# A change to a kernel

A Trainium2 kernel in raw Bass. Each change is traced through the code before it is run; then its result is given, and at the end why.

## The inputs

From the reference program:

~~~python
kernel_name = 'mk_decoder_preln_d1_seqx_r2_84d666'
~~~

The reference program's inputs, by name, type and shape:

~~~text
x: float32 [16, 100, 512]
ctx_1024: float32 [16, 722, 512]
L0_attn_WQ: float32 [512, 2048]
L0_attn_bQ: float32 [2048]
L0_attn_WK: float32 [512, 512]
L0_attn_bK: float32 [512]
L0_attn_WV: float32 [512, 2048]
L0_attn_bV: float32 [2048]
L0_attn_WO: float32 [512, 512]
L0_attn_bO: float32 [512]
L0_attn_sink_scalars: float32 [64]
L0_attn_v_nulls: float32 [64, 32]
L0_xattn_Wq: float32 [512, 512]
L0_xattn_bq: float32 [512]
L0_xattn_Wk: float32 [512, 512]
L0_xattn_bk: float32 [512]
L0_xattn_Wv: float32 [512, 512]
L0_xattn_bv: float32 [512]
L0_xattn_Wo: float32 [512, 512]
L0_xattn_bo: float32 [512]
L0_ffn_w_freq_real: float32 [512, 512]
L0_ffn_w_freq_imag: float32 [512, 512]
L0_ffn_bias: float32 [512]
~~~

## The kernel

This version passes the check below. Parts that the changes do not touch are left out, as marked.

~~~python
from contextlib import ExitStack
import numpy as np
import concourse.bass as bass
import concourse.mybir as mybir
F32 = mybir.dt.float32
F32R = mybir.dt.float32r
ALU = mybir.AluOpType
ACT = mybir.ActivationFunctionType
AX = mybir.AxisListType
B, T, D, KV = 16, 100, 512, 722
DH, NH, NBR = 32, 16, 4
CC = D // 128
BRANCHES = [(16, 0), (128, 16), (128, 0), (256, 144)]
LIVE = [br for br, (high, low) in enumerate(BRANCHES) if low < T]
NL = len(LIVE)
# ... lines 16 to 19 left out
RMS_EPS = float(np.finfo(np.float32).eps)
REMOVED = -3.0e38
class At:
    def __init__(self, const, reg=None, factor=1):
        self.const, self.reg, self.factor = const, reg, factor
    def next(self, n=1):
        return At(self.const + n, self.reg, self.factor)
    def count(self, per, k):
        n = self.const * per + k
        return n if self.reg is None else self.reg * (self.factor * per) + n
def need(eng, sem, value):
    if not isinstance(value, int) or value > 0:
        eng.wait_ge(sem, value)
def settle(eng):
    eng.nop(nofuse=True)
class Order:
    def __init__(self, eng, sem):
        self.eng, self.sem, self.n = eng, sem, 0
    def mark(self, ins):
        ins.then_inc(self.sem, 1)
        self.n += 1
        return self.n
    def after(self, n):
        self.eng.wait_ge(self.sem, n)
    def finish(self):
        if self.n:
            self.eng.wait_ge(self.sem, self.n)
            self.eng.sem_clear(self.sem)
# ... lines 48 to 52 left out
def row_stats(dve, order, x, stats, mv, done):
    order.after(order.mark(dve.bn_stats(stats, x)))
    order.after(order.mark(dve.bn_aggr(mv, stats)))
    dve.tensor_scalar(mv[:, 1:2], mv[:, 1:2], LN_EPS, None, ALU.add).then_inc(done, 1)
def spectral_program(nc, A, M):
    FOLDS = ("pp", "mp", "pm", "mm")
    even, pairs, odd = slice(0, D // 2 + 1), slice(1, D // 2), slice(D // 2 + 1, D)
    with ExitStack() as ctx:
        sb = lambda n, s, d=F32: ctx.enter_context(nc.sbuf_tensor("sp_" + n, s, d))
        sem = lambda n: ctx.enter_context(nc.semaphore("sp_" + n))
        W = {n: sb("W" + n, [128, CC, D]) for n in FOLDS}
        Y = W["pp"]
        G, X = sb("G", [128, CC, D]), sb("X", [128, CC, D])
# ... lines 66 to 72 left out
        def _(sp):
            sp.dma_start(signs[:, :, :, :], A["fold_signs"]).then_inc(signs_in, 16)
            for c in range(CC):
                rows = slice(128 * c, 128 * c + 128)
                for n in FOLDS:
                    sp.dma_start(W[n][:, c, :], A["W" + n][rows, :]).then_inc(loaded[c], 16)
                sp.dma_start(G[:, c, :], A["dft"][rows, :]).then_inc(loaded[c], 16)
# ... lines 80 to 114 left out
        def _(act):
            for c in range(CC):
                act.wait_ge(x_mm, c + 1)
                act.activation(X[:, c, :], acc[:, c, :], ACT.Copy).then_inc(x_ready, 1)
# ... lines 119 to 121 left out
def self_program(nc, A, x1_dram, y3_dram):
    NQ = NL * D
    NQK = NQ + D
    QB = NQK // D
    HEADS = NQK // DH
    QC = NQK // 128
# ... lines 128 to 131 left out
    with ExitStack() as ctx:
        sb = lambda n, s, d=F32: ctx.enter_context(nc.sbuf_tensor("sa_" + n, s, d))
        ps = lambda n, s: ctx.enter_context(nc.psum_tensor("sa_" + n, s, F32))
        sem = lambda n: ctx.enter_context(nc.semaphore("sa_" + n))
        heads = lambda t, n: t.rearrange("p (h d) -> p h d", h=n)
# ... lines 137 to 141 left out
        bias_qk, bias_o = sb("bias_qk", [T, NQK]), sb("bias_o", [T, D])
        bv3, vn3, es3, k3, r3, cb = (sb(n, [128, CC]) for n in ("bv3", "vn3", "es3", "k3", "r3", "cb"))
        bvl = sb("bvl", [128, NL, CC])
        xin, xn, xres, x1 = (sb(n, [T, D]) for n in ("xin", "xn", "xres", "x1"))
# ... lines 146 to 149 left out
        qk, rq, ss = sb("qk", [T, NQK]), sb("rq", [T, NQK]), sb("ss", [T, HEADS])
        minus_half, step = sb("minus_half", [T, HEADS]), sb("step", [1, 1])
        tmp = sb("tmp", [T, HEADS * DH // 2])
        qkTh, qkTl = sb("qkTh", [128, QC, T], F32R), sb("qkTl", [128, QC, T], F32R)
        E = sb("E", [128, NH, NL, T])
# ... lines 155 to 158 left out
        pp, pq = ps("pp", [128, 2, 512]), ps("pq", [128, 4, 512])
        pt, pw = ps("pt", [128, 512]), ps("pw", [128, 512])
        x_in, xres_in, x1_out = sem("x_in"), sem("xres_in"), sem("x1_out")
# ... lines 162 to 166 left out
        xn_ready, y3_ready, y3_mm, y3_out = (sem(n) for n in ("xn_ready", "y3_ready", "y3_mm", "y3_out"))
        var_ready, rstd_ready, ss_ready, norm_ready = (sem(n) for n in ("var_ready", "rstd_ready", "ss_ready", "norm_ready"))
        xT_mm, xT_hi, xT_copy, xT_lo, sum_ready = (sem(n) for n in ("xT_mm", "xT_hi", "xT_copy", "xT_lo", "sum_ready"))
        v3_mm, out3_ready = sem("v3_mm"), sem("out3_ready")
        qk_mm, qk_ready, sq_ready, roped = sem("qk_mm"), sem("qk_ready"), sem("sq_ready"), sem("roped")
        v_mm, v_ready = sem("v_mm"), sem("v_ready")
        hT_mm, hT_hi, hT_lo = sem("hT_mm"), sem("hT_hi"), sem("hT_lo")
        s_mm, e_ready, masked = sem("s_mm"), sem("e_ready"), sem("masked")
# ... lines 175 to 181 left out
        stage = [E[:, :, :, :].rearrange("p h n q -> p (h n q)")[:, piece(u)] for u in range(RING)]
        sinks0, tanh0, exp0 = (qk[0:1, 64 * n:64 * n + NH * NL] for n in range(3))
        SETUP = [
            (WO[:, :, :], A["WO"].rearrange("(c p) o -> p c o", p=128)),
            (ident[:, :], A["ident"]), (cos[:, :], A["cos"]), (sin[:, :], A["sin"]),
            (bias_qk[:, 0:NQ], A["bQ"][0:1, 0:NQ].broadcast_to((T, NQ))),
            (bias_qk[:, NQ:NQK], A["bK"][0:1, :].broadcast_to((T, D))),
            (bias_o[:, :], A["bO"][0:1, :].broadcast_to((T, D))),
            (bv3[:, :], A["bV_cols"][:, NL * CC:]),
            (vn3[:, :], A["v_nulls_cols"][:, NL * CC:]),
            (es3[:, :], A["sinks_cols"][:, NL * CC:]),
            (sinks0, A["sinks"][0:1, 0:NL * NH]),
            (rq[0:1, 0:NQ], A["v_nulls"][0:1, 0:NQ]),
            (qk[0:1, D:D + NQ], A["bV"][0:1, 0:NQ]),
# ... lines 196 to 202 stand in the diff
            at = DH * k + c
            return ident[DH * k:DH * k + DH, at:at + 1].broadcast_to((DH, DH))
# ... lines 205 to 217 stand in the diff
        @block.sync
        def _(sp):
            for u, (w, cols, _, _, c, _) in enumerate(UNITS):
                if u >= RING:
# ... lines 222 to 231 stand in the diff
                    sp.wait_ge(x1_ready, b.count(1, 0))
                    sp.dma_start(batch_of(x1_dram, b, -1), x1[:, :]).then_inc(x1_out, 16)
            each_batch(sp, body)
            sp.wait_ge(y3_ready, 1)
            sp.dma_start(y3_dram, xn[0:B, :]).then_inc(y3_out, 16)
            sp.wait_ge(x1_out, 16 * B)
            sp.wait_ge(y3_out, 16)
        @block.gpsimd
        def _(pool):
            for t, a in SETUP:
                pool.dma_start(t, a).then_inc(setup_in, 16)
            pool.wait_ge(null_weights, 1)
            pool.dma_start(E[T:T + 1, :, :, :].rearrange("p h n q -> p (h n q)"),
                           E[0:1, :, :, :].rearrange("p h n q -> p (h n q)")).then_inc(null_in, 16)
            pool.wait_ge(null_values, 1)
            pool.dma_start(V[T:T + 1, :, :].rearrange("p n d -> p (n d)"),
                           V[0:1, :, :].rearrange("p n d -> p (n d)")).then_inc(null_in, 16)
            order = Order(pool, pool_order)
# ... lines 250 to 281 stand in the diff
        def _(act):
            for u, (_, _, high, _, c, to) in enumerate(UNITS):
                act.wait_ge(staged[u % RING], 16 * (u // RING + 1))
                act.activation(high[:, c, to], stage[u % RING], ACT.Copy).then_inc(hi_made, 1)
            act.wait_ge(setup_in, 16 * len(SETUP))
            act.activation(tanh0, sinks0, ACT.Tanh).then_inc(sink_steps, 1)
            act.activation(r3[:, :], es3[:, :], ACT.Tanh).then_inc(sink_steps, 1)
            act.wait_ge(sink_steps, 2)
            act.activation(exp0, tanh0, ACT.Exp).then_inc(sink_steps, 1)
            act.activation(es3[:, :], r3[:, :], ACT.Exp).then_inc(sink_steps, 1)
            act.wait_ge(sink_steps, 4)
            act.wait_ge(lo_made, len(UNITS))
            for br in range(NL):
# ... lines 295 to 301 stand in the diff
                    act.activation(V[0:T, br, :], pp[0:T, v_bank(br), :], ACT.Copy).then_inc(v_ready, 1)
                if cur:
                    need(act, num_mm, b.count(HK, 0))
                    if not prev:
                        act.wait_ge(null_in, 32)
                    value(0)
                    value(1)
                if prev:
                    need(act, y_mm, b.count(1, -1))
# ... lines 311 to 319 stand in the diff
                                       ACT.Copy).then_inc(hT_hi, 1)
                    if nxt and g == 1:
                        act.wait_ge(xT_mm, bn.count(1, 1))
                        act.activation(xTh[:, :, :], heads(pt[:, 0:CC * T], CC), ACT.Copy).then_inc(xT_hi, 1)
                for g in range(QB + 1):
                    if cur and g < NH // 4:
                        for h in range(4 * g, 4 * g + 4):
                            act.wait_ge(s_mm, b.count(NH, h + 1))
                            act.activation(E[0:T, h, :, :], heads(pq[0:T, h % 4, 0:NL * T], NL), ACT.Exp).then_inc(e_ready, 1)
                    if nxt and g:
                        n = g - 1
                        if n == 0:
                            need(act, hT_mm, bn.count(QC // 4, 0))
                        act.wait_ge(qk_ready, bn.count(QB, g))
                        act.activation(rq[:, D * n:D * n + D], qk[:, D * n:D * n + D], ACT.Square).then_inc(sq_ready, 1)
            each_batch(act, body)
        @block.vector
        def _(dve):
            for u, (_, _, high, low, c, to) in enumerate(UNITS):
                dve.wait_ge(hi_made, u + 1)
                dve.tensor_tensor(low[:, c, to], stage[u % RING], high[:, c, to].bitcast(F32),
                                  ALU.subtract).then_inc(lo_made, 1)
            order = Order(dve, dve_order)
            then = lambda ins: order.after(order.mark(ins))
            dve.wait_ge(setup_in, 16 * len(SETUP))
            dve.tensor_tensor(V[0:1, :, :].rearrange("p n d -> p (n d)"), rq[0:1, 0:NQ], qk[0:1, D:D + NQ],
                              ALU.subtract).then_inc(null_values, 1)
            then(dve.memset(pick[:, 0:64 + CAP], 0.0))
            order.mark(dve.memset(pick[:, DH - 1:DH], float(NBR)))
            order.mark(dve.memset(pick[:, 64:65], float(NBR)))
            dve.memset(pick[:, 64 + CAP:64 + DH], float(NBR)).then_inc(pick_ready, 1)
            then(dve.tensor_tensor(cb[:, :], bvl[:, 0, :], bvl[:, 1, :], ALU.add))
            then(dve.tensor_tensor(cb[:, :], cb[:, :], bvl[:, 2, :], ALU.add))
            then(dve.tensor_scalar(cb[:, :], cb[:, :], 1.0 / NBR, None, ALU.mult))
            dve.wait_ge(sink_steps, 4)
            then(dve.tensor_tensor(k3[:, :], es3[:, :], vn3[:, :], ALU.mult))
            then(dve.scalar_tensor_tensor(k3[:, :], bv3[:, :], float(T), k3[:, :], ALU.mult, ALU.add))
            then(dve.tensor_scalar(r3[:, :], es3[:, :], float(T), float(NBR), ALU.add, ALU.mult))
            then(dve.reciprocal(r3[:, :], r3[:, :]))
            order.finish()
            half = DH // 2
# ... lines 361 to 367 stand in the diff
                    even, odd = q[:, :, 0:DH:2], q[:, :, 1:DH:2]
                    first, second = r[:, :, 0:half], r[:, :, half:DH]
                    dve.wait_ge(norm_ready, bn.count(QB, n + 1))
                    then(dve.tensor_tensor(q, q, ss[:, NH * n:NH * n + NH].unsqueeze(2).broadcast_to((T, NH, DH)), ALU.mult))
                    order.mark(dve.tensor_tensor(ta, odd, sin3, ALU.mult))
                    whole = order.mark(dve.tensor_tensor(first, even, cos3, ALU.mult))
                    order.mark(dve.tensor_tensor(tb, odd, cos3, ALU.mult))
                    turned = order.mark(dve.tensor_tensor(second, even, sin3, ALU.mult))
                    order.after(whole)
                    order.mark(dve.tensor_tensor(first, first, ta, ALU.subtract))
# ... lines 378 to 390 stand in the diff
                        dve.wait_ge(rb_ready, b.count(NL, n + 1 - NL))
                        dve.tensor_tensor(rb[:, n, :], pq[:, n, 0:CC * T], rb[:, n, :], ALU.mult).then_inc(num_used, 1)
                    dve.wait_ge(num_used, b.count(NL, 2 - NL))
                    order.mark(dve.tensor_tensor(rb[:, 0, :], rb[:, 0, :], rb[:, 1, :], ALU.add))
                    dve.wait_ge(num_used, b.count(NL, 0))
# ... lines 396 to 405 stand in the diff
                    dve.wait_ge(xT_copy, bn.count(1, 1))
                    dve.tensor_tensor(xTl[:, :, :], xT[:, :, :], xTh[:, :, :].bitcast(F32), ALU.subtract).then_inc(xT_lo, 1)
                if prev:
                    need(dve, x1_out, b.count(16, -16))
                    dve.wait_ge(xres_in, b.count(16, 0))
                    dve.wait_ge(y_mm, b.count(1, 0))
                    dve.tensor_tensor(x1[:, :], pw[0:T, :], xres[:, :], ALU.add).then_inc(x1_ready, 1)
                if not (cur or nxt):
                    dve.wait_ge(y3_mm, 1)
                    dve.tensor_tensor(xn[0:B, :], pp[0:B, 0, :], bias_o[0:B, :], ALU.add).then_inc(y3_ready, 1)
# ... lines 416 to 436 stand in the diff
                    then(dve.tensor_tensor(out3[:, :, :], pw[:, 0:CC * B].rearrange("p (c b) -> p c b", c=CC),
                                           each(k3), ALU.add))
                    then(dve.tensor_tensor(out3[:, :, :], out3[:, :, :], each(r3), ALU.mult))
                    dve.tensor_tensor(out3[:, :, :], out3[:, :, :], each(cb), ALU.add).then_inc(out3_ready, 1)
# ... lines 441 to 446 stand in the diff
        def _(pe):
            pe.wait_ge(lo_made, CC * QB)
            def value(br):
                for c in range(CC):
                    if br < SV:
                        last = split3(pe, pp[0:T, v_bank(br), :], xTh[:, c, :], xTl[:, c, :],
                                      WvH[:, c, piece(br)], WvL[:, c, piece(br)], c == 0, c == CC - 1)
                    else:
# ... lines 455 to 468 stand in the diff
                    last.then_inc(hT_mm, 1)
                if prev:
                    pe.wait_ge(rden_ready, b.count(1, 0))
                    if not cur:
                        pe.wait_ge(out3_ready, 1)
                    settle(pe)
                    for n in range(NL):
                        for g in range(CC):
                            for k in range(HK):
                                rows = slice(DH * k, DH * k + DH)
                                last = pe.matmul(rb_bank[n][rows, T * g:T * g + T], spread(NL * g + n, k),
                                                 rden[rows, :], start=True, stop=True)
# ... lines 481 to 489 stand in the diff
                    need(pe, rb_ready, b.count(NL, 0))
                    for c in range(CC):
                        last = pe.transpose(pt[:, T * c:T * c + T], xn[:, 128 * c:128 * c + 128], ident[0:T, 0:T])
                    last.then_inc(xT_mm, 1)
                if cur:
                    turn(2)
                    turn(3)
                if prev:
                    pe.wait_ge(rb_ready, b.count(NL, 0))
                    pe.wait_ge(ctx_ready, b.count(1, 0))
                    for c in range(CC):
                        last = pe.matmul(pw[0:T, :], ctxT[:, c, :], WO[:, c, :], start=c == 0, stop=c == CC - 1)
                    last.then_inc(y_mm, 1)
                if not (cur or nxt):
                    pe.wait_ge(out3_ready, 1)
                    pe.wait_ge(v_ready, NL * B)
                    for c in range(CC):
                        last = pe.matmul(pp[0:B, 0, :], out3[:, c, :], WO[:, c, :], start=c == 0, stop=c == CC - 1)
                    last.then_inc(y3_mm, 1)
                if cur:
                    pe.wait_ge(hT_lo, b.count(QC // 4, QC // 4))
                for n in range(QB):
                    if cur:
                        for h in range(4 * n, 4 * n + 4):
                            if h < 4:
                                need(pe, num_used, b.count(NL, 0))
                            else:
                                pe.wait_ge(e_ready, b.count(NH, h - 3))
                            rows, g = slice(DH * (h % 4), DH * (h % 4) + DH), h // 4
                            q = lambda t: t[rows, g:NL * 4:4, :]
# ... lines 520 to 522 left out
                    if nxt:
                        if n == 0:
                            pe.wait_ge(xT_lo, bn.count(1, 1))
                        if n >= 2:
                            pe.wait_ge(qk_ready, bn.count(QB, n - 1))
# ... lines 528 to 531 left out
                        last.then_inc(qk_mm, 1)
                if cur and not nxt:
                    pe.wait_ge(sum_ready, B)
# ... lines 535 to 541 left out
                if nxt:
                    if not cur:
                        pe.wait_ge(lo_made, len(UNITS))
                    for br in range(SV):
                        pe.wait_ge(qk_ready, bn.count(QB, QB - 1 + br))
                        value(br)
                if cur:
                    pe.wait_ge(v_ready, b.count(NL, NL))
                    pe.wait_ge(masked, b.count(1, 1))
# ... lines 551 to 588 left out
def cross_program(nc, A, M, x1_dram, y3_dram, out_dram):
    NT = 13
    STEPS = [[Tile(i) for i in range(NT)][2 * s:2 * s + 2] for s in range(7)]
# ... lines 592 to 603 left out
    with ExitStack() as ctx:
        sb = lambda n, s, d=F32: ctx.enter_context(nc.sbuf_tensor("ca_" + n, s, d))
        ps = lambda n, s: ctx.enter_context(nc.psum_tensor("ca_" + n, s, F32))
        sem = lambda n: ctx.enter_context(nc.semaphore("ca_" + n))
# ... lines 608 to 614 left out
        minus_half, minus_one = sb("minus_half", [T, 1]), sb("minus_one", [128, 1])
# ... lines 616 to 625 left out
        W = [sb(f"W{r}", [128, KV]) for r in range(RING)]
# ... lines 627 to 631 left out
        xin, xn, x2 = (sb(n, [T, D]) for n in ("xin", "xn", "x2"))
# ... lines 633 to 643 left out
        ctx_in, x_in, x2_free = sem("ctx_in"), sem("x_in"), sem("x2_free")
# ... lines 645 to 653 left out
        s_mm, s_ready, shift_ready, e_ready = sem("s_mm"), sem("s_ready"), sem("shift_ready"), sem("e_ready")
# ... lines 655 to 686 left out
        def batch_of(dram, b, n):
            i = b.const + n if b.reg is None else b.reg * b.factor + (b.const + n)
            return dram[bass.ds(i, 1)].rearrange("o t d -> (o t) d")
        def tiles_at(s, b, par, tiles, prev, nxt):
            nb, np_ = b.next(1), 1 - par
            pb = b.next(-1)
            cur = [(b, par, t) for t in STEPS[s]] if tiles else []
# ... lines 694 to 706 left out
        def parts_done(b, t, before=False):
# ... lines 708 to 718 left out
        def _(sp):
            for t, a in SETUP:
                sp.dma_start(t, a).then_inc(setup_in, 16)
            for u, (w, _, _, c) in enumerate(WSPLIT):
                sp.dma_start(W[u % 4][:, 0:D] if u < 4 else S[u % 4][:, 0:D], w[128 * c:128 * c + 128, :]).then_inc(w_in, 16)
            def load_context(b, half, pieces=(0, 1)):
                k0, kn = HALVES[half]
                i = b.const + 1 if b.reg is None else b.reg * b.factor + (b.const + 1)
                for piece in pieces:
# ... lines 728 to 730 left out
                    sp.dma_start(raw[:, :, 0:kn], src.rearrange("o (c p) k -> p (o c) k", p=128)).then_inc(ctx_in, 16)
            def body(b, par, tiles, prev, nxt):
                if nxt:
                    if not tiles:
                        load_context(b, 0, (0,))
                    need(sp, xn1_ready, b.count(1, 1))
                    if not tiles:
                        sp.wait_ge(x1_whole, 16 * B)
                    sp.dma_start(xin[:, :], batch_of(x1_dram, b, 1)).then_inc(x_in, 16)
                    load_context(b, 0, (0, 1) if tiles else (1,))
                if prev:
                    sp.wait_ge(x2_free, b.count(16, 0))
                    sp.dma_start(x2[:, :], batch_of(x1_dram, b, -1)).then_inc(xb_in, 16)
                if nxt:
                    load_context(b, 1)
            sp.sem_inc(x2_free, 16)
            each_batch(sp, body)
            sp.wait_ge(x2_free, 16 * B + 16)
        @block.gpsimd
        def _(pool):
            for i in range(B):
                pool.dma_start(x1_dram[i], y3_dram[i:i + 1, :].broadcast_to((T, D)),
                               accum_op=ALU.add).then_inc(x1_whole, 16)
# ... lines 754 to 759 left out
            def key_low(bn, pn, n):
# ... lines 761 to 764 left out
                pool.tensor_tensor(KL[pn][:, g, k0:k0 + kn], K32[:, 0:kn],
                                   KH[pn][:, g, k0:k0 + kn].bitcast(F32), ALU.subtract).then_inc(k_lo, 1)
            def context_low(bn, piece):
# ... lines 768 to 771 left out
                pool.tensor_tensor(cL[:, cs, 0:kn], raw[:, :, 0:kn], cH[:, cs, 0:kn].bitcast(F32),
                                   ALU.subtract).then_inc(ctx_lo, 1)
            def shifts(tb, tp, t):
# ... lines 775 to 777 left out
                pool.tensor_scalar(shift[rows, r:r + 1], top[r][rows, 0:1], -SCALE, None,
                                   ALU.mult).then_inc(shift_ready, 1)
            def weights(tb, tp, t):
                r, rows = ring(t, tp), slice(0, t.rows)
                pool.wait_ge(e_ready, tb.count(NT, t.i + 1))
                pool.wait_ge(f_ready, tb.count(NT, t.i + 1))
                k = slot(t)
                pool.tensor_tensor(S[k][rows, :], S[k][rows, :], W[r][rows, :], ALU.subtract).then_inc(p_ready, 1)
            def inverse(tb, tp, t):
# ... lines 787 to 790 left out
                pool.tensor_tensor(rZ[rows, k:k + 1], Z[rows, r:r + 1], minus_one[rows, :], ALU.pow).then_inc(rz_ready, 1)
            def place_output(tb, tp, t):
# ... lines 793 to 798 left out
                pool.tensor_tensor(ctxT[:, n, :], NR[:, 0, :], NR[:, 1, :], ALU.mult).then_inc(ot_ready, 1)
            def query_low(bn):
                pool.drain()
                for h in range(4):
# ... lines 803 to 805 left out
                    pool.tensor_tensor(QL[rows, :, cols], qT[rows, :, :], QH[rows, :, cols].bitcast(F32),
                                       ALU.subtract).then_inc(q_lo, 1)
                pool.wait_ge(q_hi, bn.count(5, 5))
                pool.wait_ge(q_lo, bn.count(5, 4))
                pool.tensor_tensor(chunks(RL[3 * DH:128, :], 4)[:, :, 0:REST], qT[3 * DH:128, :, T - REST:T],
                                   chunks(RH[3 * DH:128, :], 4)[:, :, 0:REST].bitcast(F32),
                                   ALU.subtract).then_inc(q_lo, 1)
                pool.wait_ge(q_lo, bn.count(5, 5))
            def body(b, par, tiles, prev, nxt):
                bn, pn = b.next(), 1 - par
                for s in range(7):
                    cur, last, old, coming = tiles_at(s, b, par, tiles, prev, nxt)
                    first, second = (slices(s, part, b, par, tiles, nxt) for part in range(2))
                    for x in last:
                        weights(*x)
                    for x in last:
                        inverse(*x)
                    for x in cur:
                        shifts(*x)
                    if s == 0 and nxt:
                        pool.wait_ge(var1_ready, bn.count(1, 1))
                        pool.tensor_tensor(rstd[:, :], mv[:, 1:2], minus_half[:, :], ALU.pow).then_inc(rstd1_ready, 1)
                    if s == 3 and prev:
                        pool.wait_ge(var2_ready, b.count(1, 0))
                        pool.tensor_tensor(rstd[:, :], mv[:, 1:2], minus_half[:, :], ALU.pow).then_inc(rstd2_ready, 1)
                    if s in (1, 4) and nxt:
                        context_low(bn, 2 * (s // 3) + 1)
                    if s == 4 and prev:
                        pool.wait_ge(xn2_ready, b.count(1, 0))
                        pool.tensor_tensor(x2[:, :], x2[:, :], bias_f[:, :], ALU.add).then_inc(x2f_ready, 1)
                    if s == 5 and nxt:
                        query_low(bn)
                    for x in first + second:
                        if SLICES[x[2]][1] == "K":
                            key_low(*x)
                    for x in old:
                        place_output(*x)
                    if s in (0, 3) and nxt:
                        context_low(bn, 2 * (s // 3))
                    if s == 1 and prev:
                        pool.wait_ge(bias_ready, 1)
                        pool.wait_ge(xb_in, b.count(16, 0))
                        pool.tensor_tensor(x2[:, :], x2[:, :], bias_o[:, :], ALU.add).then_inc(xb_ready, 1)
                order.finish()
            each_batch(pool, body)
        @block.tensor
        def _(pe):
# ... lines 853 to 939 left out
            def body(b, par, tiles, prev, nxt):
                bn = b.next()
                for s in range(7):
                    cur, last, old, coming = tiles_at(s, b, par, tiles, prev, nxt)
                    if old:
                        weights_T(*old[0])
                    if coming:
                        score(*coming[0])
                    for x in slices(s, 0, b, par, tiles, nxt):
                        project(*x)
                    if old:
                        values(*old[0])
                    if s == 5 and prev:
                        pe.wait_ge(x2T_ready, b.count(1, 0))
                        for c in range(CC):
                            ins = pe.matmul(pX[0:T, :], xT[:, c, :], M[:, c, :], start=c == 0, stop=c == CC - 1)
                        ins.then_inc(f_mm, 1)
                    if s == 1 and nxt:
                        pe.wait_ge(xn1_ready, bn.count(1, 1))
                        transposed(xn, x1T_mm)
                    if len(old) > 1:
                        weights_T(*old[1])
                    if len(coming) > 1:
                        score(*coming[1])
                    if s == 2 and prev:
                        if nxt:
                            pe.wait_ge(q_ready, bn.count(CC, CC))
                        pe.wait_ge(ot_ready, b.count(GROUPS, 0))
                        for c in range(CC):
                            ins = pe.matmul(pX[0:T, :], ctxT[:, c, :], WoT[:, c, :], start=c == 0, stop=c == CC - 1)
                        ins.then_inc(y_mm, 1)
                    for x in slices(s, 1, b, par, tiles, nxt):
                        project(*x)
                    if s == 1 and nxt:
                        pe.wait_ge(x1T_ready, bn.count(1, 1))
                        for o in range(CC):
                            for c in range(CC):
                                ins = pe.matmul(pX[:, T * o:T * o + T], WqT[:, c, 128 * o:128 * o + 128], xT[:, c, :],
                                                start=c == 0, stop=c == CC - 1)
                        ins.then_inc(q_mm, 1)
                    if s == 4 and prev:
                        pe.wait_ge(xn2_ready, b.count(1, 0))
                        transposed(xn, x2T_mm)
                    if len(old) > 1:
                        values(*old[1])
            each_batch(pe, body)
        @block.scalar
        def _(act):
# ... lines 988 to 1024 left out
            def exps(tb, tp, t):
# ... lines 1026 to 1028 left out
                act.activation(S[slot(t)][rows, :], S[slot(t)][rows, :], ACT.Exp, bias=shift[rows, r:r + 1],
                               scale=SCALE).then_inc(e_ready, 1)
# ... lines 1031 to 1051 left out
            def body(b, par, tiles, prev, nxt):
                bn, pn = b.next(), 1 - par
                for s in range(7):
                    cur, last, old, coming = tiles_at(s, b, par, tiles, prev, nxt)
# ... lines 1056 to 1105 left out
        def _(dve):
# ... lines 1107 to 1116 left out
            def body(b, par, tiles, prev, nxt):
                bn, pb = b.next(), b.next(-1)
                for s in range(7):
                    cur, last, old, coming = tiles_at(s, b, par, tiles, prev, nxt)
# ... lines 1121 to 1128 left out
                    for k in range(TOPK // 8):
# ... lines 1130 to 1138 left out
                        for tb, tp, t in cur:
# ... lines 1140 to 1149 left out
                            ins = dve.match_replace(W[r][rows, :], eight, W[r][rows, :], REMOVED)
# ... lines 1151 to 1185 left out
def program(nc, A, out):
# ... lines 1187 to 1189 left out
    with nc.sbuf_tensor("spectral_M", [128, CC, D], F32) as M:
        spectral_program(nc, A, M)
        cross_program(nc, A, M, x1_dram, y3_dram, out)
def kernel(**inputs):
# ... lines 1194 to 1214 left out
    rope = np.arange(T)[:, None] * freq[None, :]
# ... lines 1216 to 1234 left out
    A = {k: nc.dram_tensor("in_" + k, v.shape, F32, kind="ExternalInput").ap() for k, v in arrays.items()}
# ... lines 1236 to 1239 left out
~~~

## The check

Each version is built for the chip and then run in the instruction-level simulator with its race detector on. The run must end, and the outputs must be finite and agree with the reference within bounds. A version can fail by a data race, a semaphore race, a deadlock, NaN or inf, wrong values, a read of memory that it has not written, or a refusal by the build. The simulator fills memory that was never written with NaN and refuses most reads of bytes that still belong to an earlier tile.

## Change 1, to the kernel above

~~~diff
--- before.py
+++ after.py
@@ -196,7 +196,7 @@
         ]
         SETUP += [(bvl[:, n, :], A["bV_cols"][:, CC * n:CC * n + CC]) for n in range(NL)]
         SETUP += [(Wv[:, c, :], A["WV"][128 * c:128 * c + 128, SV * D:]) for c in range(CC)]
-        v_bank, qk_bank, hT_bank = (lambda br: br % 2), (lambda n: n % 2), (lambda g: (g + 1) % 2)
+        v_bank, qk_bank, hT_bank = (lambda br: br % 2), (lambda n: n % 2), (lambda g: (1, 1, 0, 1)[g])
         def picker(c):
             return pick[:, 64:64 + DH] if c == 0 else pick[:, DH - 1 - c:2 * DH - 1 - c]
         def spread(c, k):
@@ -205,13 +205,15 @@
         rb_bank = [pq[:, 3, T:T + CC * T], pt[:, 0:CC * T], pw[:, 0:CC * T]]
         block = ctx.enter_context(nc.Block())
         def each_batch(eng, body):
-            body(At(-1), cur=False, prev=False, nxt=True)
-            body(At(0), cur=True, prev=False, nxt=True)
-            body(At(1), cur=True, prev=True, nxt=True)
-            with eng.Fori(2, B - 1) as i:
-                body(At(0, i), cur=True, prev=True, nxt=True)
-            body(At(B - 1), cur=True, prev=True, nxt=False)
-            body(At(B), cur=False, prev=True, nxt=False)
+            body(At(-2), cur=False, prev=False, nxt=False, far=True)
+            body(At(-1), cur=False, prev=False, nxt=True, far=True)
+            body(At(0), cur=True, prev=False, nxt=True, far=True)
+            body(At(1), cur=True, prev=True, nxt=True, far=True)
+            with eng.Fori(2, B - 2) as i:
+                body(At(0, i), cur=True, prev=True, nxt=True, far=True)
+            body(At(B - 2), cur=True, prev=True, nxt=True, far=False)
+            body(At(B - 1), cur=True, prev=True, nxt=False, far=False)
+            body(At(B), cur=False, prev=True, nxt=False, far=False)
         def batch_of(dram, b, n):
             i = b.const + n if b.reg is None else b.reg + (b.const + n)
             return dram[bass.ds(i, 1)].rearrange("o t d -> (o t) d")
@@ -222,10 +224,10 @@
                     sp.wait_ge(hi_made, u - RING + 1)
                     sp.wait_ge(lo_made, u - RING + 1)
                 sp.dma_start(stage[u % RING], w[128 * c:128 * c + 128, cols]).then_inc(staged[u % RING], 16)
-            def body(b, cur, prev, nxt):
-                if nxt:
-                    need(sp, xn_ready, b.count(1, 1))
-                    sp.dma_start(xin[:, :], batch_of(A["x"], b, 1)).then_inc(x_in, 16)
+            def body(b, cur, prev, nxt, far):
+                if far:
+                    need(sp, xn_ready, b.count(1, 2))
+                    sp.dma_start(xin[:, :], batch_of(A["x"], b, 2)).then_inc(x_in, 16)
                 if prev:
                     need(sp, x1_ready, b.count(1, -1))
                     sp.dma_start(xres[:, :], batch_of(A["x"], b, -1)).then_inc(xres_in, 16)
@@ -250,32 +252,42 @@
             order.mark(pool.memset(minus_half[:, :], -0.5))
             order.finish()
             one = pool.to_reg(1.0)
-            def body(b, cur, prev, nxt):
+            def body(b, cur, prev, nxt, far):
                 bn = b.next()
+                def mask(g):
+                    pool.wait_ge(e_ready, b.count(NH, 4 * g + 4))
+                    order.mark(pool.tensor_tensor(step[:, :], minus_half[0:1, 0:1], minus_half[0:1, 0:1], ALU.mult))
+                    for br in LIVE:
+                        high, low = BRANCHES[br]
+                        part = E[0:T, 4 * g:4 * g + 4, br, :]
+                        windows = [(-low, 1)] + ([(high - 1, -1)] if high < T else [])
+                        for base, sign in windows:
+                            order.after(order.n)
+                            ins = pool.affine_select(
+                                out=part, in_=part, compare_op=ALU.is_ge, fill=one, base=base,
+                                pattern=[[0, 4], [sign, T]], channel_multiplier=-sign)
+                            if (g, br, sign) == (NH // 4 - 1, LIVE[-1], windows[-1][1]):
+                                ins.then_inc(masked, 1)
+                            else:
+                                order.mark(ins)
+                def power(n):
+                    part = ss[:, NH * n:NH * n + NH]
+                    pool.wait_ge(ss_ready, bn.count(QB, n + 1))
+                    pool.tensor_tensor(part, part, minus_half[:, 0:NH], ALU.pow).then_inc(norm_ready, 1)
+                if cur:
+                    mask(0)
+                    mask(1)
                 if nxt:
-                    pool.wait_ge(var_ready, bn.count(1, 1))
+                    power(0)
+                if cur:
+                    mask(2)
+                    mask(3)
+                if nxt:
+                    for n in range(1, QB):
+                        power(n)
+                if far:
+                    pool.wait_ge(var_ready, b.next(2).count(1, 1))
                     pool.tensor_tensor(rstd[:, :], mv[:, 1:2], minus_half[:, 0:1], ALU.pow).then_inc(rstd_ready, 1)
-                for g in range(QB + 1):
-                    if cur and g < NH // 4:
-                        pool.wait_ge(e_ready, b.count(NH, 4 * g + 4))
-                        order.mark(pool.tensor_tensor(step[:, :], minus_half[0:1, 0:1], minus_half[0:1, 0:1], ALU.mult))
-                        for br in LIVE:
-                            high, low = BRANCHES[br]
-                            part = E[0:T, 4 * g:4 * g + 4, br, :]
-                            windows = [(-low, 1)] + ([(high - 1, -1)] if high < T else [])
-                            for base, sign in windows:
-                                order.after(order.n)
-                                ins = pool.affine_select(
-                                    out=part, in_=part, compare_op=ALU.is_ge, fill=one, base=base,
-                                    pattern=[[0, 4], [sign, T]], channel_multiplier=-sign)
-                                if (g, br, sign) == (NH // 4 - 1, LIVE[-1], windows[-1][1]):
-                                    ins.then_inc(masked, 1)
-                                else:
-                                    order.mark(ins)
-                    if nxt and g:
-                        part = ss[:, NH * (g - 1):NH * g]
-                        pool.wait_ge(ss_ready, bn.count(QB, g))
-                        pool.tensor_tensor(part, part, minus_half[:, 0:NH], ALU.pow).then_inc(norm_ready, 1)
                 order.finish()
             each_batch(pool, body)
         @block.scalar
@@ -295,7 +307,7 @@
                 w = exp0[:, NH * br:NH * br + NH].unsqueeze(2).broadcast_to((1, NH, T))
                 last = act.activation(E[0:1, :, br, :], w, ACT.Copy)
             last.then_inc(null_weights, 1)
-            def body(b, cur, prev, nxt):
+            def body(b, cur, prev, nxt, far):
                 bn = b.next()
                 def value(br):
                     act.wait_ge(v_mm, b.count(NL, br + 1))
@@ -311,9 +323,9 @@
                     for n in range(NL):
                         act.wait_ge(rb_mm, b.count(HK * NL, HK * (n + 1 - NL)))
                         act.activation(rb[:, n, :], rb_bank[n], ACT.Copy).then_inc(rb_ready, 1)
-                if cur:
-                    value(2)
                 for g in range(QC // 4):
+                    if cur and g == 1:
+                        value(2)
                     if cur:
                         act.wait_ge(hT_mm, b.count(QC // 4, g + 1))
                         act.activation(qkTh[:, 4 * g:4 * g + 4, :], heads(pp[:, hT_bank(g), 0:4 * T], 4),
@@ -361,7 +373,7 @@
             seg = lambda t, n: heads(t[:, D * n:D * n + D], NH)
             cos3, sin3 = (t[:, :].unsqueeze(1).broadcast_to((T, NH, half)) for t in (cos, sin))
             ta, tb = (heads(tmp[:, NH * half * n:NH * half * (n + 1)], NH) for n in range(2))
-            def body(b, cur, prev, nxt):
+            def body(b, cur, prev, nxt, far):
                 bn = b.next()
                 def rope(n):
                     q, r = seg(qk, n), seg(rq, n)
@@ -378,13 +390,32 @@
                     order.after(turned)
                     dve.tensor_tensor(second, second, tb, ALU.add).then_inc(roped, 1)
                     order.after(order.n)
-                if nxt:
-                    dve.wait_ge(x_in, bn.count(16, 16))
+                def statistics():
+                    dve.wait_ge(x_in, b.next(2).count(16, 16))
                     row_stats(dve, order, xin[:, :], stats[:, :], mv[:, :], var_ready)
-                    need(dve, xT_mm, b.count(1, 1))
-                    dve.wait_ge(rstd_ready, bn.count(1, 1))
+                def normalised():
+                    need(dve, xT_mm, b.count(1, 2))
+                    dve.wait_ge(rstd_ready, b.next(2).count(1, 1))
                     dve.tensor_scalar(xn[:, :], xin[:, :], mv[:, 0:1], rstd[:, :],
                                       ALU.subtract, ALU.mult).then_inc(xn_ready, 1)
+                def low(g):
+                    dve.wait_ge(hT_hi, b.count(QC // 4, g + 1))
+                    dve.tensor_tensor(qkTl[:, 4 * g:4 * g + 4, :], heads(pp[:, hT_bank(g), 0:4 * T], 4),
+                                      qkTh[:, 4 * g:4 * g + 4, :].bitcast(F32), ALU.subtract).then_inc(hT_lo, 1)
+                def biased(n):
+                    dve.wait_ge(qk_mm, bn.count(QB, n + 1))
+                    dve.tensor_tensor(qk[:, D * n:D * n + D], pp[0:T, qk_bank(n), :],
+                                      bias_qk[:, D * n:D * n + D], ALU.add).then_inc(qk_ready, 1)
+                def squares(n):
+                    part = ss[:, NH * n:NH * n + NH]
+                    dve.wait_ge(sq_ready, bn.count(QB, n + 1))
+                    ins = dve.tensor_reduce(part, seg(rq, n), AX.X, ALU.add)
+                    if n < NL:
+                        then(ins)
+                        ins = dve.tensor_scalar(part, part, 1.0 / DH, RMS_EPS, ALU.mult, ALU.add)
+                    ins.then_inc(ss_ready, 1)
+                if cur:
+                    low(0)
                 if prev:
                     dve.wait_ge(num_mm, b.count(HK, 0))
                     for n in range(NL):
@@ -396,10 +427,8 @@
                     order.after(order.n)
                     dve.tensor_tensor(rb[:, 0, :], rb[:, 0, :], rb[:, 2, :], ALU.add).then_inc(ctx_ready, 1)
                 if cur:
-                    for g in range(QC // 4):
-                        dve.wait_ge(hT_hi, b.count(QC // 4, g + 1))
-                        dve.tensor_tensor(qkTl[:, 4 * g:4 * g + 4, :], heads(pp[:, hT_bank(g), 0:4 * T], 4),
-                                          qkTh[:, 4 * g:4 * g + 4, :].bitcast(F32), ALU.subtract).then_inc(hT_lo, 1)
+                    for g in range(1, QC // 4):
+                        low(g)
                 if nxt:
                     dve.wait_ge(xT_hi, bn.count(1, 1))
                     dve.tensor_copy(xT[:, :, :], heads(pt[:, 0:CC * T], CC)).then_inc(xT_copy, 1)
@@ -416,21 +445,17 @@
                 if nxt:
                     at = bn.const if bn.reg is None else bn.reg + bn.const
                     dve.tensor_reduce(xsum[:, :, bass.ds(at, 1)], xT[:, :, :], AX.X, ALU.add).then_inc(sum_ready, 1)
-                    for n in range(QB + 2):
-                        if n < QB:
-                            dve.wait_ge(qk_mm, bn.count(QB, n + 1))
-                            dve.tensor_tensor(qk[:, D * n:D * n + D], pp[0:T, qk_bank(n), :],
-                                              bias_qk[:, D * n:D * n + D], ALU.add).then_inc(qk_ready, 1)
-                        if 0 < n <= QB:
-                            part = ss[:, NH * (n - 1):NH * n]
-                            dve.wait_ge(sq_ready, bn.count(QB, n))
-                            ins = dve.tensor_reduce(part, seg(rq, n - 1), AX.X, ALU.add)
-                            if n <= NL:
-                                then(ins)
-                                ins = dve.tensor_scalar(part, part, 1.0 / DH, RMS_EPS, ALU.mult, ALU.add)
-                            ins.then_inc(ss_ready, 1)
-                        if n > 1:
-                            rope(n - 2)
+                    biased(0)
+                    biased(1)
+                    squares(0)
+                    biased(2)
+                    squares(1)
+                    rope(0)
+                    biased(3)
+                    squares(2)
+                    squares(3)
+                if far:
+                    statistics()
                 if cur and not nxt:
                     each = lambda t: t[:, :].unsqueeze(2).broadcast_to((128, CC, B))
                     dve.wait_ge(v3_mm, 1)
@@ -441,6 +466,13 @@
                 if cur:
                     dve.wait_ge(den_mm, b.count(HK, HK))
                     dve.reciprocal(rden[:, :], pq[:, 3, 0:T]).then_inc(rden_ready, 1)
+                if nxt:
+                    rope(1)
+                    rope(2)
+                if far:
+                    normalised()
+                if nxt:
+                    rope(3)
                 order.finish()
             each_batch(dve, body)
         @block.tensor
@@ -455,14 +487,16 @@
                         last = pe.matmul(pp[0:T, v_bank(br), :], xT[:, c, :], Wv[:, c, piece(br - SV)],
                                          start=c == 0, stop=c == CC - 1)
                 last.then_inc(v_mm, 1)
-            def body(b, cur, prev, nxt):
+            def body(b, cur, prev, nxt, far):
                 bn = b.next()
                 def turn(g):
                     pe.wait_ge(roped, b.count(QB, g + 1))
-                    if g < 2:
-                        pe.wait_ge(v_ready, b.count(NL, 2 + g))
+                    if g == 0:
+                        pe.wait_ge(v_ready, b.count(NL, 2))
+                    elif g == 2:
+                        pe.wait_ge(v_ready, b.count(NL, 3))
                     else:
-                        pe.wait_ge(hT_lo, b.count(QC // 4, g - 1))
+                        pe.wait_ge(hT_lo, b.count(QC // 4, (g + 1) // 2))
                     for i in range(4):
                         last = pe.transpose(pp[:, hT_bank(g), T * i:T * i + T],
                                             rq[:, 128 * (4 * g + i):128 * (4 * g + i) + 128], ident[0:T, 0:T])
@@ -481,9 +515,9 @@
                                 if g == CC - 1:
                                     last.then_inc(rb_mm, 1)
                 if cur:
+                    turn(0)
                     pe.wait_ge(v_ready, b.count(NL, 1))
                     value(2)
-                    turn(0)
                     turn(1)
                 if nxt:
                     pe.wait_ge(xn_ready, bn.count(1, 1))
~~~

### Trace

1. The diff, hunk by hunk.
- `hT_bank`: from banks 1,0,1,0 of `pp` to 1,1,0,1.
- `each_batch`: adds `body(At(-2), cur=False, prev=False, nxt=False, far=True)`, a `far` flag, loop `Fori(2, B - 2)`, and a peeled `B - 2`.
- sync: `xin` load is gated by `far`, with offset 2; semaphores `xn_ready`, `x_in`.
- gpsimd: order is now mask 0, 1, power 0, mask 2, 3, power 1..3, then `rstd` under `far`. Touches `E`, `ss`, `masked`, `norm_ready`.
- scalar: `value(2)` moves behind the first `qkTh` copy.
- vector, first hunks: helpers `statistics`, `normalised`, `low`, `biased`, `squares`; `low(0)` moves to the front.
- vector, later hunks: the ropes are split, with `statistics` after `squares(3)` and `normalised` between `rope(2)` and `rope(3)`.
- tensor: `turn` gets new waits; order is turn 0, value 2, turn 1.

Constants: `T` = 100 gives `NL` = 3, so `QB` = 4, `QC // 4` = 4, `B` = 16.

2. Banks of `pp`. Can a turn overwrite bytes still being read? `turn(0)` writes bank 1 after `v_ready` reaches 3b+2, so ACT has read both value banks. `value(2)` writes bank 0, read out at `v_ready` 3b+1. `turn(1)` writes bank 1 again after `hT_lo` 4b+1. `low(0)` itself waits for `hT_hi` 4b+1, so both readers are done. `turn(2)` writes bank 0 after `v_ready` 3b+3. `turn(3)` writes bank 1 after `hT_lo` 4b+2, that is, after `low(1)`. The projections follow `pe.wait_ge(hT_lo, b.count(QC // 4, QC // 4))`. No conflict in a steady trip.

3. ACT against PE in a steady trip. ACT copies turn 0, increments `hT_hi`, then waits for `v_mm` 3b+3. PE issues `value(2)` right after `turn(0)` and needs only `v_ready` 3b+1. `turn(1)` needs `low(0)`, which is now first on Vector. The chain closes: turn 0, ACT copy, low 0, turn 1. `value(2)` reads `xT` before the PE transposes that precede the next write of `xT`, so this read stays ordered.

4. `xin` and `xn`, two batches ahead. For b = -2, `b.count(1, 2)` is 0, so no wait, and batch 0 is loaded; `x_in` goes to 16. Vector waits for `b.next(2).count(16, 16)` = 16. For b = -1 the load waits for `xn_ready` 1, and `xn` is rewritten after `xT_mm` 1, the transposes of batch 0. In the loop at i = 7 the load is batch 9, after `xn_ready` 9; `normalised` waits for `xT_mm` 9 and `rstd_ready` 10. The last far body is i = 13, batch 15. `body(14)` has `far=False`, so no index reaches 16. The counts agree.

5. Pool against Vector in a steady trip. `rope(0)` waits for `norm_ready` 4(b+1)+1, which needs masks 0 and 1, hence `e_ready` 16b+8. ACT produces heads 0 to 7 at g = 0 and 1, and the PE scores for these wait on no later rope. `squares(1)` needs ACT past heads 8 to 11, which PE can issue with `e_ready` up to 16b+8. Masks 2 and 3 need `e_ready` 16b+16. Before them stands only `power(0)`, fed by `squares(0)`. `masked` still sits on the last select of g = 3. The deferred ropes 1 and 2 come after `den_mm`, which needs `masked` and the value matmuls, not these two ropes of the same trip. No cycle here.

6. Operands of the moved instructions: the tensors, shapes and engines are unchanged. `power(n)` spans `ss[:, NH * n:NH * n + NH]`, the same 16 columns as before. `rope(2)` then `rope(3)` back to back already existed at old n = 4 and 5. Whether `Order.finish` resets `n` falls in left-out lines and does not decide this trace.

7. What does the new first body execute on each engine? `body(At(-2), ...)` has `cur`, `prev` and `nxt` all false. Blocks under those names are skipped, but unchanged code tests a negation. On Vector:

`if not (cur or nxt):`
`dve.wait_ge(y3_mm, 1)`
`dve.tensor_tensor(xn[0:B, :], pp[0:B, 0, :], bias_o[0:B, :], ALU.add).then_inc(y3_ready, 1)`

Formerly only `body(At(B), ...)` met this condition. Now `not (False or False)` is true at b = -2 as well. The block lies between unchanged context lines of the vector body, before `if far: statistics()`. The diff does not alter its condition.

8. Who can raise `y3_mm`? PE runs the same `each_batch`. Its body at b = -2 reaches:

`if not (cur or nxt):`
`pe.wait_ge(out3_ready, 1)`
`pe.wait_ge(v_ready, NL * B)`

The block is unchanged context or printed code. `out3_ready` is incremented only by the Vector line under `if cur and not nxt`, with b = 15. `v_ready` must reach 48, which needs 16 batches of ACT copies fed by PE value matmuls. Both lie after this point in program order. The only increment of `y3_mm` is `last.then_inc(y3_mm, 1)`, behind these two waits.

9. Could another engine free it? At b = -2 Vector holds at `y3_mm` ≥ 1 with value 0, before `row_stats`; `var_ready` stays 0. Pool holds at `var_ready` ≥ 1. SP loads batch 0, then in `body(-1)` holds at `xn_ready` ≥ 1. ACT skips to `body(-1)` and waits for `xT_mm` ≥ 1, which PE never raises. PE holds at `out3_ready` ≥ 1. The Trainium skill's page on debugging hangs names such an unsatisfiable set of semaphore waits as a usual cause of a hang. The engine queues here are in program order, so nothing behind the waits can start. This happens on every schedule.

10. Does anything fail earlier? The setup, the splits of the weights and the DMAs of null rows are unchanged, and the one new load before the hang writes `xin`, which nobody else accesses then. The y3 matmuls on unwritten `out3`, and the Vector read of bank 0, never run because their waits hold. `stage` shares bytes with `E`, not with `xin`.

11. Weighing. The pipelining across banks, `xn` and the ropes closes for steady trips. The extra prologue body meets the tail condition `not (cur or nxt)`, so Vector waits for PE, and PE waits for Vector work of b = 15. This is certain and is met first, before any batch is processed. The forecast is a deadlock in the opening body of `self_program`.

Verdict before the run: it deadlocks (chance of passing: 2 in 100).

### Result

The version deadlocked.

~~~text
DeadlockException: Deadlock detected!
simulate(): machine quiescent with 27 timeline(s) still parked — deadlock:
  core 0 I-1013: parked on SemWait { wait: SyncWait { sync_type: semaphore, id: 123, ant_name: Some("sa_y3_mm"), wait_mode: sem_ge_imm, wait_value: Some(1), wait_reg: None }, receive_overhead_ns: 7 }
  core 0 I-108: parked on SemWait { wait: SyncWait { sync_type: semaphore, id: 121, ant_name: Some("sa_xn_ready"), wait_mode: sem_ge_imm, wait_value: Some(1), wait_reg: None }, receive_overhead_ns: 0 }
  core 0 I-1637: parked on SemWait { wait: SyncWait { sync_type: semaphore, id: 135, ant_name: Some("sa_out3_ready"), wait_mode: sem_ge_imm, wait_value: Some(1), wait_reg: None }, receive_overhead_ns: 12 }
  core 0 I-189: parked on SemWait { wait: SyncWait { sync_type: semaphore, id: 125, ant_name: Some("sa_var_ready"), wait_mode: sem_ge_imm, wait_value: Some(1), wait_reg: None }, receive_overhead_ns: 35 }
[cut]
~~~

## Trying a fix

Steps 7 to 9 found this fault. The `sa_y3_mm` wait for 1 is Vector's, the `sa_out3_ready` wait for 1 is PE's, `sa_var_ready` holds Pool and `sa_xn_ready` holds SP. The added `body(At(-2), ...)` sets it off by meeting both printed tail tests; both must exclude it. The message is cut after four waits.

~~~diff
--- before.py
+++ after.py
@@ -440,5 +440,5 @@
                     dve.wait_ge(y_mm, b.count(1, 0))
                     dve.tensor_tensor(x1[:, :], pw[0:T, :], xres[:, :], ALU.add).then_inc(x1_ready, 1)
-                if not (cur or nxt):
+                if prev and not cur:
                     dve.wait_ge(y3_mm, 1)
                     dve.tensor_tensor(xn[0:B, :], pp[0:B, 0, :], bias_o[0:B, :], ALU.add).then_inc(y3_ready, 1)
@@ -535,5 +535,5 @@
                         last = pe.matmul(pw[0:T, :], ctxT[:, c, :], WO[:, c, :], start=c == 0, stop=c == CC - 1)
                     last.then_inc(y_mm, 1)
-                if not (cur or nxt):
+                if prev and not cur:
                     pe.wait_ge(out3_ready, 1)
                     pe.wait_ge(v_ready, NL * B)
~~~

Only `body(At(B), ...)` has `prev` true and `cur` false, so each y3 block runs once, at the end, as before the change. At b = -2 Vector reaches `statistics`, raises `var_ready`, and Pool and `xn_ready` follow. No count or allocation changes. The remaining risk is an ordering fault in the moved ropes, masks or `pp` banks that the early deadlock hid; their printed waits close, so a pass is likely. Chance of passing: 86 in 100.

The patched version passed the check.

The patch cures the fault. The printed code shows that both tail tests had to stop matching the first body: with Vector's alone changed, PE would still hold at `out3_ready`, and with PE's alone changed, Vector would still hold at `y3_mm`. With `prev and not cur`, each y3 block runs only in `body(At(B), ...)`. The two-batch prefetch and all overlap of the change stay, and nothing is given up. The hunks were not run apart, and the patched version was not run on a chip.

## Why change 1 failed

The rule comes from the code: a wait never ends if its only increment lies behind a second wait whose own only increment lies behind the first. Before the change, every call except the closing `body(At(B), ...)` had `cur` or `nxt` true, which protected the tail blocks. The Trainium skill's page on debugging hangs lists unsatisfiable semaphore waits as a cause, so a chip would hang too (not run).

The trace in hindsight. Steps 7 and 8 decided it, and both hold; step 9 foresaw the waits that the message prints. Recounted and right: `NL * B` = 48, the load count at b = -2 is 0, the last far body is i = 13 loading batch 15, `norm_ready` 4b+5, `turn(3)` at `hT_lo` 4b+2.

Step 3's "`value(2)` reads `xT`" rests on `SV`, whose definition is left out. Step 5's account of what `den_mm` needs rests on left-out matmuls. The patched version's pass settles for the simulator the doubts on banks, masks and ropes in steps 2 to 6, but not for a chip.

To carry over. When a software pipeline gains a call with a new combination of flags, evaluate every unchanged condition for that call on each engine, negated ones such as `not (cur or nxt)` above all, and check that the waits it lets through can be met at that point.
